# Repacking the score tiles in their PSUM banks and merging the causal-mask matmuls of the attention step

A Trainium2 kernel in raw Bass, reviewed for correctness before it was run.

## The reference

~~~python
import numpy as np
import jax
import jax.numpy as jnp
def _softmax(x, axis=-1):
    return jax.nn.softmax(x, axis=axis)
def _gelu(x):
    return jax.nn.gelu(x, approximate=True)
def _silu(x):
    return jax.nn.silu(x)
def _sigmoid(x):
    return jax.nn.sigmoid(x)
def _layernorm(x, axis=-1, eps=1e-05):
    m = jnp.mean(x, axis=axis, keepdims=True)
    v = jnp.var(x, axis=axis, keepdims=True)
    return (x - m) / jnp.sqrt(v + eps)
def _scatter_add(tgt, idx, src, axis=0):
    return tgt.at[idx].add(src)
def _segment_sum(src, seg, n):
    return jax.ops.segment_sum(src, seg, n)
kernel_name = 'mk_vit_tower_cls_d1_tok_img1024_r4_9a590f'
def setup_inputs(seed: int=0):
    np.random.seed(seed)
    _w = jnp.asarray
    def _rec_inputs():
        import jax
        import jax.numpy as jnp
        _rk = jax.random.key(seed)
        x = -0.000125008 + 0.999885 * jax.random.normal(jax.random.fold_in(_rk, 1), (16, 512, 256, 4), jnp.float32)
        cls_tok = 0.02 * jax.random.normal(jax.random.fold_in(_rk, 5), (1, 1, 256), jnp.float32)
        return (x, cls_tok)
    x, cls_tok = _rec_inputs()
    def _L0_tok_setup():
        import jax, jax.numpy as jnp
        import numpy as np
        key = jax.random.key(seed)
        k1, k2, k3 = jax.random.split(key, 3)
        B, H, I, O, Dp1 = (4, 512, 256, 256, 4)
        x = jax.random.normal(k1, (B, H, I, Dp1), dtype=jnp.float32)
        weight = 0.1 * jax.random.normal(k2, (O, Dp1), dtype=jnp.float32)
        weighted_sum = 0.1 * jax.random.normal(k3, (O, I), dtype=jnp.float32)
        return {'x': x, 'weight': weight, 'weighted_sum': weighted_sum}
    _L0_tok_all = _L0_tok_setup()
    _L0_tok_in = {k: v for k, v in _L0_tok_all.items() if k in ('weight', 'weighted_sum')}
    del _L0_tok_all
    def _L0_attn_setup():
        import jax, jax.numpy as jnp
        import numpy as np
        import math
        D_MODEL, D_C, D_R, NH = (256, 128, 32, 16)
        HD = D_MODEL // NH
        B, T = (2, 512)
        def _rope_tables(T, d_R):
            inv_freq = 1.0 / 10000.0 ** (jnp.arange(0, d_R, 2, dtype=jnp.float32) / d_R)
            t = jnp.arange(T, dtype=jnp.float32)
            freqs = jnp.outer(t, inv_freq)
            return (jnp.cos(freqs), jnp.sin(freqs))
        def _rotary_apply(x, cos, sin):
            d = x.shape[-1]
            x1, x2 = (x[..., :d // 2], x[..., d // 2:])
            return jnp.concatenate([x1 * cos - x2 * sin, x2 * cos + x1 * sin], axis=-1)
        key = jax.random.key(seed)
        ks = jax.random.split(key, 8)
        s = lambda fan_in: 1.0 / math.sqrt(fan_in)
        return {'x': jax.random.normal(ks[0], (B, T, D_MODEL), jnp.float32), 'W_kv_down': jax.random.normal(ks[1], (D_MODEL, D_C), jnp.float32) * s(D_MODEL), 'W_k_up': jax.random.normal(ks[2], (D_C, D_MODEL), jnp.float32) * s(D_C), 'W_v_up': jax.random.normal(ks[3], (D_C, D_MODEL), jnp.float32) * s(D_C), 'W_q': jax.random.normal(ks[4], (D_MODEL, D_MODEL), jnp.float32) * s(D_MODEL), 'W_q_rope': jax.random.normal(ks[5], (D_MODEL, D_R), jnp.float32) * s(D_MODEL), 'W_k_rope': jax.random.normal(ks[6], (D_C, D_R), jnp.float32) * s(D_C), 'W_o': jax.random.normal(ks[7], (D_MODEL, D_MODEL), jnp.float32) * s(D_MODEL)}
    _L0_attn_all = _L0_attn_setup()
    _L0_attn_in = {k: v for k, v in _L0_attn_all.items() if k in ('W_kv_down', 'W_k_up', 'W_v_up', 'W_q', 'W_q_rope', 'W_k_rope', 'W_o')}
    del _L0_attn_all
    def _L0_ffn_setup():
        import jax, jax.numpy as jnp
        import numpy as np
        EPS = 1e-08
        def _ternary_linear(x, w):
            alpha = jnp.mean(jnp.abs(w))
            w_t = jnp.sign(w) * (jnp.abs(w) > 0.5 * alpha).astype(w.dtype)
            w_q = w + jax.lax.stop_gradient(w_t - w)
            d = x.shape[-1]
            rms = jnp.sqrt(jnp.sum(x * x, axis=-1, keepdims=True)) / jnp.sqrt(jnp.asarray(d, x.dtype))
            x_norm = x / (rms + EPS)
            return jnp.einsum('bsd,fd->bsf', x_norm, w_q)
        key = jax.random.key(seed)
        k1, k2, k3 = jax.random.split(key, 3)
        d_model, d_ff = (256, 1024)
        B, S = (4, 1024)
        x = jax.random.normal(k1, (B, S, d_model), dtype=jnp.float32)
        w_up = jax.random.normal(k2, (d_ff, d_model), dtype=jnp.float32) * 0.02
        w_down = jax.random.normal(k3, (d_model, d_ff), dtype=jnp.float32) * 0.02
        return {'x': x, 'w_up': w_up, 'w_down': w_down}
    _L0_ffn_all = _L0_ffn_setup()
    _L0_ffn_in = {k: v for k, v in _L0_ffn_all.items() if k in ('w_up', 'w_down')}
    del _L0_ffn_all
    return {'x': x, 'cls_tok': cls_tok, 'L0_tok_weight': _L0_tok_in['weight'], 'L0_tok_weighted_sum': _L0_tok_in['weighted_sum'], 'L0_attn_W_kv_down': _L0_attn_in['W_kv_down'], 'L0_attn_W_k_up': _L0_attn_in['W_k_up'], 'L0_attn_W_v_up': _L0_attn_in['W_v_up'], 'L0_attn_W_q': _L0_attn_in['W_q'], 'L0_attn_W_q_rope': _L0_attn_in['W_q_rope'], 'L0_attn_W_k_rope': _L0_attn_in['W_k_rope'], 'L0_attn_W_o': _L0_attn_in['W_o'], 'L0_ffn_w_up': _L0_ffn_in['w_up'], 'L0_ffn_w_down': _L0_ffn_in['w_down']}
def reference(x, cls_tok, L0_tok_weight, L0_tok_weighted_sum, L0_attn_W_kv_down, L0_attn_W_k_up, L0_attn_W_v_up, L0_attn_W_q, L0_attn_W_q_rope, L0_attn_W_k_rope, L0_attn_W_o, L0_ffn_w_up, L0_ffn_w_down):
    import jax
    import jax.numpy as jnp
    def _L0_tok_ref(x, weight, weighted_sum):
        import jax, jax.numpy as jnp
        import numpy as np
        return jnp.einsum('bhid,oi,od->bho', x, weighted_sum, weight)
    def _L0_attn_ref(x, W_kv_down, W_k_up, W_v_up, W_q, W_q_rope, W_k_rope, W_o):
        import jax, jax.numpy as jnp
        import numpy as np
        import math
        D_MODEL, D_C, D_R, NH = (256, 128, 32, 16)
        HD = D_MODEL // NH
        B, T = (2, 512)
        def _rope_tables(T, d_R):
            inv_freq = 1.0 / 10000.0 ** (jnp.arange(0, d_R, 2, dtype=jnp.float32) / d_R)
            t = jnp.arange(T, dtype=jnp.float32)
            freqs = jnp.outer(t, inv_freq)
            return (jnp.cos(freqs), jnp.sin(freqs))
        def _rotary_apply(x, cos, sin):
            d = x.shape[-1]
            x1, x2 = (x[..., :d // 2], x[..., d // 2:])
            return jnp.concatenate([x1 * cos - x2 * sin, x2 * cos + x1 * sin], axis=-1)
        Bb, Tt, _ = x.shape
        cos, sin = _rope_tables(Tt, D_R)
        cos = cos[None]
        sin = sin[None]
        c_kv = x @ W_kv_down
        k_rope = _rotary_apply(c_kv @ W_k_rope, cos, sin)
        k = (c_kv @ W_k_up).reshape(Bb, Tt, NH, HD)
        v = (c_kv @ W_v_up).reshape(Bb, Tt, NH, HD)
        q = (x @ W_q).reshape(Bb, Tt, NH, HD)
        q_rope = _rotary_apply(x @ W_q_rope, cos, sin)
        scale = math.sqrt(HD + D_R)
        scores = jnp.einsum('bqhd,bkhd->bhqk', q, k)
        scores = scores + jnp.einsum('bqr,bkr->bqk', q_rope, k_rope)[:, None]
        scores = scores / scale
        causal = jnp.triu(jnp.ones((Tt, Tt), dtype=bool), k=1)
        scores = jnp.where(causal[None, None], -jnp.inf, scores)
        w = jax.nn.softmax(scores, axis=-1)
        attn = jnp.einsum('bhqk,bkhd->bqhd', w, v).reshape(Bb, Tt, D_MODEL)
        return attn @ W_o
    def _L0_ffn_ref(x, w_up, w_down):
        import jax, jax.numpy as jnp
        import numpy as np
        EPS = 1e-08
        def _ternary_linear(x, w):
            alpha = jnp.mean(jnp.abs(w))
            w_t = jnp.sign(w) * (jnp.abs(w) > 0.5 * alpha).astype(w.dtype)
            w_q = w + jax.lax.stop_gradient(w_t - w)
            d = x.shape[-1]
            rms = jnp.sqrt(jnp.sum(x * x, axis=-1, keepdims=True)) / jnp.sqrt(jnp.asarray(d, x.dtype))
            x_norm = x / (rms + EPS)
            return jnp.einsum('bsd,fd->bsf', x_norm, w_q)
        h = jax.nn.gelu(_ternary_linear(x, w_up), approximate=False)
        return _ternary_linear(h, w_down)
    h = _L0_tok_ref(x, L0_tok_weight, L0_tok_weighted_sum)
    h = jnp.concatenate([jnp.broadcast_to(cls_tok, (h.shape[0], 1, h.shape[2])), h], axis=1)
    h = h + _L0_attn_ref(_layernorm(h, axis=-1), L0_attn_W_kv_down, L0_attn_W_k_up, L0_attn_W_v_up, L0_attn_W_q, L0_attn_W_q_rope, L0_attn_W_k_rope, L0_attn_W_o)
    h = h + _L0_ffn_ref(_layernorm(h, axis=-1), L0_ffn_w_up, L0_ffn_w_down)
    return h
_drawn_inputs = setup_inputs
def setup_inputs(seed=0):
    import zlib
    import numpy as np
    out = dict(_drawn_inputs(seed))
    spreads = {}
    factors = {}
    for name, (base, spread) in spreads.items():
        noise = np.random.default_rng([zlib.crc32(name.encode()), seed]).standard_normal(out[name].shape)
        drawn = base * np.exp(spread * noise) if base else spread * noise
        out[name] = jnp.asarray(drawn.astype(out[name].dtype))
    for name, factor in factors.items():
        out[name] = (out[name] * factor).astype(out[name].dtype)
    return out
~~~

## The kernel before

This version passed the check below.

Parts that the change does not touch are left out, as marked.

~~~python
from contextlib import ExitStack
import concourse.bass as bass
from concourse import mybir
F32 = mybir.dt.float32
F32R = mybir.dt.float32r
BF16 = mybir.dt.bfloat16
ALU = mybir.AluOpType
ACT = mybir.ActivationFunctionType
AX_X = mybir.AxisListType.X
P = 128
LN_EPS = 1e-5
RMS_EPS = 1e-8
MASKED = -1e30
def constant_layout(head_count, tokens):
    widths = {"identity": P, "causal": P, "fold": 64, "select": 2, "head_of": 2 * head_count,
              "ones": P, "powers": 8, "rope": tokens}
    at, first = {}, 0
    for name, width in widths.items():
        at[name] = (first, width)
        first += width
    return at, first
def vit_tower_kernel(nc, x, cls_tok, tok_weight, tok_sum, w_kv_down, w_k_up, w_v_up, w_q,
                     w_q_rope, w_k_rope, w_o, w_ffn_up, w_ffn_down, constants, out):
    B, T, _, DIN = x.shape
    D = cls_tok.shape[2]
    DC = w_kv_down.shape[1]
    DR = w_q_rope.shape[1]
    FF = w_ffn_up.shape[0]
    H = 16
    HD = D // H
    TT = T // P
    FT = D // P
    KT = D * DIN // P
    GT = FF // P
    HALF = DR // 2
    GH = 4
    NG = H // GH
    SCALE = float(HD + DR) ** -0.5
    CONTENT = 3 * HD
    ROWS = CONTENT + DR
    CROSS = 2 * DR + 2
    LAG = 3
    VW = HD + 1
    OW = 32
    RING = 2
    at, n_const = constant_layout(H, T)
    PAIRS = TT // 2
    XU = KT // 2
    GU = GT // 2
    S_AT = {0: (0, 0), 2: (0, P), 3: (1, 0), 1: (2, 0)}
    PT_AT = {0: (0, 0), 1: (1, 0), 3: (1, 3 * P), 2: (2, 0)}
    S_ORDER = (0, 2, 3, 1)
    PT_UNITS = (512, 512, 256)
    PW = sum(PT_UNITS)
    ctx = ExitStack()
    with ctx:
        def sb(name, shape, dt=F32):
            return ctx.enter_context(nc.sbuf_tensor(name, shape, dt))
        def sem(name):
            return ctx.enter_context(nc.semaphore(name))
        bank = [ctx.enter_context(nc.psum_tensor(f"bank{n}", [P, 512], F32)) for n in range(8)]
        const = sb("const", [P, n_const])
        def table(name):
            first, width = at[name]
            return const[:, first:first + width]
        ident = table("identity")
        ones = table("ones")
        powers = table("powers").rearrange("p (k i) -> p k i", k=2)
        ident_b = sb("ident_b", [P, P], BF16)
        causal_b = sb("causal_b", [P, P], BF16)
        tok_hi = sb("tok_hi", [P, KT, D], F32R)
        tok_lo = sb("tok_lo", [P, KT, D], F32R)
        widths = {"kv_down": FT * DC, "k_up": D, "v_up": D, "q": FT * D, "o": FT * D,
                  "rot_q": FT * P, "rot_k": P}
        w_at, n_w = {}, 0
        for name, width in widths.items():
            w_at[name] = n_w
            n_w += width
        w_hi = sb("w_hi", [P, n_w], F32R)
        w_lo = sb("w_lo", [P, n_w], F32R)
        up_T = sb("up_T", [P, FT, FF], F32R)
        down_T = sb("down_T", [P, GT, D], F32R)
        k0_hi = sb("k0_hi", [P, FT, H], F32R)
        k0_lo = sb("k0_lo", [P, FT, H], F32R)
        k0_rope = sb("k0_rope", [P, H])
        v0_all = sb("v0_all", [P, D])
        def weight(half, name, tile, width, first, count):
            a = w_at[name] + tile * width + first
            return half[:, a:a + count]
        x_in = sb("x_in", [P, TT, D * DIN])
        xT_hi = sb("xT_hi", [P, RING, T], F32R)
# ... lines 92 to 100 left out
        qk = sb("qk", [P, 2, 2, FT, T], F32R)
        q_stack = sb("q_stack", [P, 2 * GH, T], F32R)
        k_stack = sb("k_stack", [P, 2 * GH, T], F32R)
        prod = sb("prod", [P, T])
        rope = sb("rope", [2 * DR, 2, T], F32R)
# ... lines 106 to 146 left out
        scratch = nc.dram_tensor("qk_scratch", [2, 2, 2, FT, P, T], F32, kind="Internal").ap()
        rope_scratch = nc.dram_tensor("rope_scratch", [2, 2, DR, 2, T], F32, kind="Internal").ap()
# ... lines 149 to 198 left out
        numbers = sorted(s.num for s in cleared)
        assert numbers == list(range(numbers[0], numbers[0] + len(numbers)))
        HALVES = ((0, 0), (1, 0), (0, 1))
        w_half = (w_hi, w_lo)
        x_tiles = x.rearrange("b (i p) c d -> b p i (c d)", p=P)
        out_tiles = out[:, 1:T + 1, :].rearrange("b (i p) n -> b p i n", p=P)
        SETUP_UNITS = 4 + 8
        N_WEIGHTS = 13
        with nc.Block() as block:
# ... lines 208 to 247 left out
            def _(dve):
# ... lines 249 to 260 left out
                nc.vector.tensor_reduce(tiny[:, 0:1], up_raw, AX_X, ALU.add,
                                        apply_absolute_value=True)
                nc.vector.tensor_reduce(tiny[:, 1:2], down_raw, AX_X, ALU.add,
                                        apply_absolute_value=True).then_inc(s_abs, 1)
                nc.vector.tensor_copy(ident_b[:, :], ident)
                nc.vector.tensor_copy(causal_b[:, :], table("causal"))
                for j in range(2):
                    nc.vector.tensor_copy(
                        k_cross[2 * DR:CROSS, j, :],
                        table("select")[2 * DR:CROSS, j:j + 1].broadcast_to([2, T]))
                a, k = w_at["rot_q"], w_at["rot_k"]
                nc.vector.memset(k_rope_twice, 0.0)
# ... lines 273 to 282 left out
                nc.vector.tensor_copy(k_rope_twice[:, 0:2 * DR].rearrange("p (r n) -> p r n", r=2),
                                      sk.unsqueeze(1).broadcast_to([P, 2, DR]))
                nc.vector.tensor_copy(rk[:, DR + HALF:2 * DR], sk[:, 0:HALF]).then_inc(s_weight_raw, 1)
                dve.wait_ge(s_total, 1)
                link(nc.vector.tensor_scalar(tiny[:, 2:4], bank[7][:, 0:2], 1.0 / (D * FF), 0.5,
                                             ALU.mult, ALU.mult))
                link(nc.vector.tensor_scalar(tiny[:, 4:6], tiny[:, 2:4], -1.0, None, ALU.mult))
                for n, w in enumerate((up_raw, down_raw)):
                    link(nc.vector.tensor_scalar(above, w, tiny[:, 2 + n:3 + n], None, ALU.is_gt))
                    last = nc.vector.scalar_tensor_tensor(
# ... lines 293 to 307 left out
                def raise_base(values):
                    for n, (value, eps) in enumerate(values):
                        last = nc.vector.tensor_scalar(base[0:1, n, 0:1], value, eps, None, ALU.add)
                    last.then_inc(s_setup_base, 1)
                    raised[0] += 1
                    dve.wait_ge(s_setup_root, raised[0])
                def norm_row(src, dst, rms):
# ... lines 315 to 324 left out
                    nc.vector.tensor_scalar(dst, src, moments[0:1, 0, 0:1], scale,
                                            ALU.subtract, ALU.mult).then_inc(s_cls_dve, 1)
                norm_row(row[0:1, 0, :], row[0:1, 2, :], False)
                dve.wait_ge(s_cls_pe, 1)
                nc.vector.tensor_copy(tiny[:, 8:10], bank[7][:, 8:10]).then_inc(s_cls_dve, 1)
# ... lines 330 to 343 left out
                nc.vector.tensor_copy(k0_rope[:, :],
                                      tiny[:, 13:14].broadcast_to([P, H])).then_inc(s_cls_dve, 1)
                dve.wait_ge(s_cls_pe, 4)
                nc.vector.tensor_copy(v0_all[:, :], bank[6][:, 0:D])
                link(nc.vector.tensor_tensor(row[0:1, 1, :], bank[6][0:1, 256:512], row[0:1, 0, :],
                                             ALU.add))
                norm_row(row[0:1, 1, :], row[0:1, 2, :], True)
                dve.wait_ge(s_cls_pe, 5)
                nc.vector.tensor_copy(tiny[:, 8:10], bank[7][:, 8:10]).then_inc(s_cls_dve, 1)
# ... lines 353 to 368 left out
            def _(act):
# ... lines 370 to 384 left out
                nc.scalar.activation(tiny[:, 48:56], bank[7][:, 48:56], ACT.Gelu).then_inc(s_cls_act, 1)
            @block.tensor
            def _(pe):
                pe.wait_ge(s_weights, 16 * N_WEIGHTS)
                pe.wait_ge(s_abs, 1)
                nc.tensor.matmul(bank[7][:, 0:2], ones, tiny[:, 0:2], start=True,
                                 stop=True).then_inc(s_total, 1)
                pe.wait_ge(s_tok_prod, 1)
                for n in range(SETUP_UNITS):
# ... lines 394 to 401 left out
                    for j in range(4):
# ... lines 403 to 408 left out
                        else:
                            gt, t = 2 * (n - 8) + j // 2, j % 2
                            src = down_raw[:, t * FF + gt * P:t * FF + gt * P + P]
                        last = nc.tensor.transpose(bank[n % 4][:, j * P:j * P + P], src, ident)
                    last.then_inc(s_setup_full, 1)
                def mm(dst, pairs):
                    for n, (a, b) in enumerate(pairs):
                        last = nc.tensor.matmul(dst, a, b, start=n == 0, stop=n == len(pairs) - 1)
                    return last
# ... lines 418 to 456 left out
        SLOTS = 3 * H
        SCHEDULE = ("f f . f f . f f . f f . f f f f "
                    "b f b f bf b f f f b fb f b f bf b "
                    "b . b . b . b . b . b . b . b b").split()
        BACK, FRONT = TT + 4 + PAIRS * (GU // 2 + 3), PAIRS * XU + 14
        assert len(SCHEDULE) == SLOTS and "".join(SCHEDULE).count("b") == BACK
        assert "".join(SCHEDULE).count("f") == FRONT
        def images(parts):
            bank_of, fill_of, read_of, before = {}, {}, {}, {}
            fills, reads = [0] * 8, [0] * 8
            def place(unit, n, own_fill=True):
                bank_of[unit], before[unit] = n, reads[n]
                fills[n] += own_fill
# ... lines 470 to 509 left out
            def place_front(k):
# ... lines 511 to 521 left out
                for unit in (("c", k), ("q", k, 0), ("q", k, 1), ("k", k, 0), ("k", k, 1),
                             ("rot", k), ("v", k, 0), ("v", k, 1), ("rope", k), ("s0", k)):
                    place_turn(unit)
                    yield
            attended = [k for k, part in enumerate(parts) if part["attend"]]
            def head_at(step):
                if 0 <= step < H * len(attended):
                    return attended[step // H], step % H
            def pair_at(step):
# ... lines 531 to 533 left out
            def steps_of(k):
                first = H * attended.index(k)
                return range(first, first + H + (LAG + 1) * (k == attended[-1]))
            for step in range(H * len(attended) + 1):
                if head_at(step):
                    place_in_turn(("s", *head_at(step), 0), 0)
                if pair_at(step):
                    place_in_turn(("m", *pair_at(step)), 0)
                if head_at(step):
                    place_in_turn(("s", *head_at(step), 1), 0)
                    place_in_turn(("s", *head_at(step), 2), 0)
                    for u in range(3):
                        place_in_turn(("sT", *head_at(step), u), 2)
            for k, part in enumerate(parts):
                if part["attend"]:
                    for g in range(NG):
                        place(("o", k, g), 7, own_fill=False)
                    for g in range(1, NG):
                        place_stack(k, g)
# ... lines 553 to 560 left out
                if part["front"]:
                    place_stack(k + 1, 0)
            nb = [sum(bool(q["back"]) for q in parts[:k]) for k in range(len(parts) + 1)]
            na = [sum(bool(q["attend"]) for q in parts[:k]) for k in range(len(parts) + 1)]
            nf = [sum(bool(q["front"]) for q in parts[:k]) for k in range(len(parts) + 1)]
            def full(*unit):
                return filled[bank_of[unit]], fill_of[unit]
# ... lines 568 to 571 left out
            def turns(back, front, k):
# ... lines 573 to 579 left out
                if not part["attend"]:
                    take("".join(SCHEDULE))
                    return
                for slot in range(3 * len(steps_of(k))):
                    if slot < SLOTS:
                        take(SCHEDULE[slot])
                    yield
            def run_parts(attend, back, front):
                for k, part in enumerate(parts):
                    slots = turns(back, front, k)
                    if part["attend"]:
# ... lines 591 to 595 left out
            with nc.Block() as block:
                @block.sync
                def _(sp):
                    def load_stack(parity, g):
                        t, first = divmod(g * GH * HD, P)
                        for w, stack, halves in ((0, q_stack, (0, 1, 0)), (1, k_stack, (0, 0, 1))):
                            for r, half in enumerate(halves):
                                sp.dma_start(
                                    stack[r * HD:(r + 1) * HD,
# ... lines 605 to 607 left out
                            if g < 2:
                                sp.dma_start(
                                    stack[CONTENT:ROWS, g * GH:(g + 1) * GH, :].bitcast(F32),
                                    rope_scratch[parity, w, :, 0:1, :].broadcast_to([DR, GH, T])
                                    ).then_inc(s_stack[g], 16)
                    def load_cross(parity):
                        for w, cross, halves in ((0, q_cross, (1, 0)), (1, k_cross, (0, 1))):
                            for n, half in enumerate(halves):
                                sp.dma_start(
                                    cross[n * DR:(n + 1) * DR, :, :].bitcast(F32),
                                    rope_scratch[parity, w, :, half:half + 1, :].broadcast_to([DR, 2, T])
                                    ).then_inc(s_cross, 16)
                    def store_rows(k, p, parity, image):
                        sp.wait_ge(s_out, PAIRS * nb[k] + p + 1)
                        sp.dma_start(out_tiles[bass.ds(image, 1), :, 2 * p:2 * p + 2, :]
                                     .rearrange("b p i n -> p (b i) n"),
                                     xn[:, 2 * p:2 * p + 2, :]).then_inc(s_stored, 16)
                    for k, part in enumerate(parts):
                        if part["attend"]:
                            if k and parts[k - 1]["attend"]:
# ... lines 628 to 670 left out
                def _(pool):
# ... lines 672 to 676 left out
                    def raise_next(k):
                        pool.wait_ge(s_base_next, nf[k] + 1)
                        nc.gpsimd.tensor_tensor(root_next[:, 0, :], base_next[:, 0, :], powers[:, 0, :],
                                                ALU.pow).then_inc(s_root_next, 1)
                    for k, part in enumerate(parts):
                        if part["front"]:
                            raise_next(k)
                        if part["back"]:
                            if na[k]:
                                pool.wait_ge(s_p0, na[k])
                            for i in range(TT):
                                nc.gpsimd.tensor_tensor(
                                    p0_v0[:, i, :].rearrange("p (n d) -> p n d", d=HD),
                                    v0_all[:, :].rearrange("p (n d) -> p n d", d=HD),
                                    p0[:, i, :].unsqueeze(2).broadcast_to([P, H, HD]),
                                    ALU.mult).then_inc(s_p0v0, 1)
                            raise_base(slice(0, TT), "back", k)
# ... lines 694 to 720 left out
                def _(act):
                    def copy(dst, src):
                        return nc.scalar.activation(dst, src, ACT.Copy)
                    def attend(k, parity, slot):
                        for step in steps_of(k):
                            slot()
                            if pair_at(step):
                                m = step // 2 - 1
# ... lines 729 to 738 left out
                            head = head_at(step - LAG)
                            for u, n in enumerate(PT_UNITS):
                                if head:
                                    at = step - LAG
# ... lines 743 to 749 left out
                                if u == 1:
                                    slot()
                            at = step - LAG - 1
                            if head_at(at) and at % GH == GH - 1:
# ... lines 754 to 757 left out
                                copy(oT[:, hd // GH, :], bank[7][:, :]).then_inc(drained[7], 1)
                            slot()
                    def features_hi(k, stage):
                        for f in range(FT):
# ... lines 762 to 843 left out
                def _(dve):
                    steps = [0]
                    def link(ins):
                        steps[0] += 1
                        ins.then_inc(s_dve, 1)
                        dve.wait_ge(s_dve, steps[0])
                    def low(dst, src, hi):
                        return nc.vector.tensor_tensor(dst, src, hi.bitcast(F32), ALU.subtract)
                    rstd = root[:, 0, :]
                    var = moments[:, :, 1]
                    def raise_base(values, cols=slice(0, TT)):
                        for n, (value, scale, eps) in enumerate(values):
                            last = nc.vector.tensor_scalar(base[:, n, cols], value, scale, eps,
                                                           ALU.mult, ALU.add)
                        last.then_inc(s_base, 1)
                    def norm(dst, src, moments, scale, i):
                        return nc.vector.tensor_scalar(dst[:, i, :], src[:, i, :], moments[:, i, 0:1],
                                                       scale[:, i:i + 1], ALU.subtract, ALU.mult)
                    def moments_of(tiles, src, stats, moments):
                        for i in tiles:
                            last = nc.vector.bn_stats(stats[:, i, :], src[:, i, :])
                        link(last)
                        for i in tiles:
                            last = nc.vector.bn_aggr(moments[:, i, :], stats[:, i, :])
                        link(last)
                    def features_lo(k, stage):
                        done = FT * (2 * nb[k] + nf[k + (stage != "fT0")] + (stage == "fT2"))
                        for f in range(FT):
                            dve.wait_ge(s_fT_hi, done + f + 1)
                            low(fT_lo[:, f, :], of(stage, k, f)[:, :], fT_hi[:, f, :]
                                ).then_inc(drained[bank_of[(stage, k, f)]], 1)
                    def p0_exponent(k, parity):
                        dve.wait_ge(s_shift, H * (na[k] + 1))
                        nc.vector.tensor_tensor(denom[:, :, :], shift[:, :, :].bitcast(F32),
                                                neg_s0[:, parity, :, :], ALU.subtract).then_inc(s_p0_in, 1)
                    def attend(k, parity, slot):
                        if nf[k]:
                            dve.wait_ge(*read("s0", k - 1))
                        for step in steps_of(k):
                            hd = step % H
                            for u, tiles in enumerate(((0, 2), (3,), (1,))):
                                if head_at(step):
                                    if u == 0 and step >= 2:
                                        dve.wait_ge(s_shift, step - 1)
                                    dve.wait_ge(*full("s", k, hd, u))
                                    for i in tiles:
                                        c = S_AT[i][1]
                                        last = nc.vector.reduce_max(
                                            row_max[:, hd % 2, i:i + 1],
                                            of("s", k, hd, u)[:, c:c + P * (i + 1)], AX_X)
                                    last.then_inc(drained[bank_of[("s", k, hd, u)]], 1)
                                    if u == 2:
                                        dve.wait_ge(*read("s", k, hd, 1))
                                        dve.wait_ge(*read("s", k, hd, 2))
                                        nc.vector.scalar_tensor_tensor(
                                            out=shift[:, :, hd], in0=row_max[:, hd % 2, :], scalar=-1.0,
                                            in1=neg_s0[:, parity, :, hd], op0=ALU.mult,
                                            op1=ALU.min).then_inc(s_shift, 1)
                                        if hd == H - 1:
                                            p0_exponent(k, parity)
                                slot()
                    def back(k, parity, image):
                        if na[k]:
                            dve.wait_ge(s_p0, na[k])
                        for i in range(TT):
                            dve.wait_ge(*full("oTok", k, i))
                            o = of("oTok", k, i)[:, :].rearrange("p (n d) -> p n d", d=OW)
                            link(nc.vector.tensor_tensor(denom[:, i, :], o[:, :, HD], p0[:, i, :], ALU.add))
                            link(nc.vector.reciprocal(recip[:, i, :], denom[:, i, :]))
                            dve.wait_ge(s_p0v0, TT * nb[k] + i + 1)
                            w = p0_v0[:, i, :].rearrange("p (n d) -> p n d", d=HD)
                            nc.vector.tensor_tensor(w, o[:, :, 0:HD], w, ALU.add
                                                    ).then_inc(drained[bank_of[("oTok", k, i)]], 1)
                            dve.wait_ge(*read("oTok", k, i))
                            if i == 0:
                                dve.wait_ge(s_stored, stored(image))
                            nc.vector.tensor_tensor(
                                xn[:, i, :].rearrange("p (n d) -> p n d", d=HD), w,
                                recip[:, i, :].unsqueeze(2).broadcast_to([P, H, HD]),
                                ALU.mult).then_inc(s_xn_b, 1)
                            yield
# ... lines 925 to 1045 left out
                    run_parts(attend, back, front)
                @block.tensor
                def _(pe):
                    fT = (fT_hi, fT_lo)
                    cT = (cT_hi, cT_lo)
                    def claim(*unit):
                        if before[unit] > 0:
                            pe.wait_ge(drained[bank_of[unit]], before[unit])
                        return bank[bank_of[unit]]
                    def product(dst, pairs):
                        for n, (lhsT, rhs) in enumerate(pairs):
                            last = nc.tensor.matmul(dst, lhsT, rhs, start=n == 0,
                                                    stop=n == len(pairs) - 1)
                        return last
                    def fill(unit, dst, pairs):
                        product(dst, pairs).then_inc(filled[bank_of[unit]], 1)
                    def from_features(name, width, first):
                        return [(weight(w_half[a], name, f, width, first, P), fT[c][:, f, :])
                                for f in range(FT) for a, c in HALVES]
                    def from_latent(name, first):
                        return [(weight(w_half[a], name, 0, 0, first, P), cT[c]) for a, c in HALVES]
                    def transpose_features(k, stage, rows, ready, count):
                        for f in range(FT):
                            claim(stage, k, f)
                        for i in range(TT):
                            pe.wait_ge(ready, count + i + 1)
                            for f in range(FT):
                                last = nc.tensor.transpose(of(stage, k, f)[:, i * P:i * P + P],
                                                           rows[:, i, f * P:f * P + P], ident)
                                if i == TT - 1:
                                    last.then_inc(filled[bank_of[(stage, k, f)]], 1)
                    def features_split(k, stage):
                        for f in range(FT):
                            pe.wait_ge(*read(stage, k, f))
                    def scores(k, hd, u):
                        g = hd // GH
                        slot = (g % 2) * GH + hd % GH
                        if u == 0 and hd % GH == 0 and (k, g) in stack_load:
                            pe.wait_ge(s_stack[g % 2], stack_load[(k, g)])
                        dst = claim("s", k, hd, u)
                        for i in (i for i in S_ORDER if S_AT[i][0] == u):
                            c, n = S_AT[i][1], P * (i + 1)
                            nc.tensor.matmul(dst[:, c:c + n], q_stack[0:ROWS, slot, i * P:i * P + P],
                                             k_stack[0:ROWS, slot, 0:n], start=True, stop=False)
                            last = nc.tensor.matmul(dst[:, c + n - P:c + n], ident_b[:, :],
                                                    causal_b[:, :], start=False, stop=True)
                        last.then_inc(filled[bank_of[("s", k, hd, u)]], 1)
                    def shift_rows(k, m):
                        pe.wait_ge(s_shift, H * na[k] + 2 * m + 2)
                        dst = claim("m", k, m)
                        for i in range(TT):
                            last = nc.tensor.matmul(dst[2 * DR:CROSS, i * P:i * P + P],
                                                    shift[:, i, 2 * m:2 * m + 2].bitcast(F32), ident,
                                                    start=True, stop=True)
                        last.then_inc(filled[bank_of[("m", k, m)]], 1)
                    def transposed_scores(k, hd, u):
                        slot = (hd // GH % 2) * GH + hd % GH
                        if u == 0 and hd == 0:
                            pe.wait_ge(s_cross, 64 * (na[k] + 1))
                        if u == 0 and hd % 2 == 0:
                            pe.wait_ge(*read("m", k, hd // 2))
                        dst = claim("sT", k, hd, u)
                        for j in (j for j in (0, 1, 3, 2) if PT_AT[j][0] == u):
                            c, n = PT_AT[j][1], T - j * P
                            keys = slice(j * P, j * P + P)
                            nc.tensor.matmul(dst[:, c:c + n], k_stack[0:ROWS, slot, keys],
                                             q_stack[0:ROWS, slot, j * P:T], start=True, stop=False)
                            nc.tensor.matmul(dst[:, c:c + n], k_cross[0:CROSS, hd % 2, keys],
                                             q_cross[0:CROSS, hd // 2 % 2, j * P:T],
                                             start=False, stop=False)
                            last = nc.tensor.matmul(dst[:, c:c + P], causal_b[:, :], ident_b[:, :],
                                                    start=False, stop=True)
                        last.then_inc(filled[bank_of[("sT", k, hd, u)]], 1)
                    def sum_values(k, parity, hd):
                        if hd % GH == 0:
                            claim("o", k, hd // GH)
                        r = OW * (hd % GH)
                        for u in range(3):
                            pe.wait_ge(*read("sT", k, hd, u))
                        for j in range(TT):
                            u, c = PT_AT[j]
                            last = nc.tensor.matmul(bank[7][r:r + OW, j * P:T],
                                                    v[:, parity, j, hd * VW:hd * VW + OW],
                                                    probs_T[:, hd % 2, 512 * u + c:512 * u + c + T - j * P],
                                                    start=j == 0, stop=j == TT - 1)
                        last.then_inc(s_pv, 1)
                    def attend(k, parity, slot):
                        for step in steps_of(k):
                            head, last_head = head_at(step - LAG), head_at(step - LAG - 1)
                            if head_at(step):
                                scores(*head_at(step), 0)
                            slot()
                            if pair_at(step):
                                shift_rows(*pair_at(step))
                            if head_at(step):
                                scores(*head_at(step), 1)
                            for u in range(2):
                                if head:
                                    transposed_scores(*head, u)
                            slot()
                            if head_at(step):
                                scores(*head_at(step), 2)
                            if head:
                                transposed_scores(*head, 2)
                            if last_head:
                                part, hd = last_head
                                if nf[part] and hd == 0:
                                    for u in range(2):
                                        pe.wait_ge(*read("v", part - 1, u))
                                sum_values(part, parts[part]["attend"][0], hd)
                            slot()
                    def back(k, parity, image):
                        if na[k]:
                            pe.wait_ge(*read("o", k - 1, NG - 1))
                        for i in range(TT):
                            dst = claim("oTok", k, i)
                            for g in range(NG):
                                last = nc.tensor.transpose(dst[:, g * P:g * P + P],
                                                           oT[:, g, i * P:i * P + P], ident)
                            last.then_inc(filled[bank_of[("oTok", k, i)]], 1)
# ... lines 1166 to 1191 left out
                        def down(p, n):
# ... lines 1193 to 1195 left out
                            for j in range(2):
                                for i in range(2):
                                    at = j * 256 + i * P
                                    for c, data in enumerate((g_hi, g_lo)):
                                        last = nc.tensor.matmul(
                                            dst[:, i * D:i * D + D], data[:, u % RING, at:at + P],
                                            down_T[:, 2 * n + j, :], start=n + j + i + c == 0,
                                            stop=n == GU - 1 and j + c == 2, skip_group_check=True)
                            last.then_inc(filled[6] if n == GU - 1 else s_down, 1)
                        for p in range(PAIRS):
# ... lines 1206 to 1224 left out
                    def front(k, parity, image):
                        def transpose_x(p, n):
                            dst = claim("xT", k, p, n)
                            for j in range(2):
                                for i in range(2):
                                    kt = 2 * n + j
                                    at = j * 256 + i * P
                                    last = nc.tensor.transpose(dst[:, at:at + P],
                                                               x_in[:, 2 * p + i, kt * P:kt * P + P], ident)
                            last.then_inc(filled[bank_of[("xT", k, p, n)]], 1)
                        def tokens(p, n):
# ... lines 1236 to 1238 left out
                            for j in range(2):
                                for i in range(2):
                                    at = j * 256 + i * P
                                    for c, (data, w) in enumerate(((xT_hi, tok_hi), (xT_hi, tok_lo),
                                                                   (xT_lo, tok_hi))):
                                        last = nc.tensor.matmul(
                                            dst[:, i * D:i * D + D], data[:, u % RING, at:at + P],
                                            w[:, 2 * n + j, :], start=n + j + i + c == 0,
                                            stop=n == XU - 1 and j == 1 and c == 2, skip_group_check=True)
                            last.then_inc(filled[6] if n == XU - 1 else s_tok_used, 1)
                        pe.wait_ge(s_x, 16 * (image + 1))
                        units = [(p, n) for p in range(PAIRS) for n in range(XU)]
                        for n, unit in enumerate(units):
                            if n >= 2:
                                tokens(*units[n - 2])
# ... lines 1254 to 1303 left out
        PER_BLOCK = 4
# ... lines 1305 to 1313 left out
_INS = ["x", "cls_tok", "L0_tok_weight", "L0_tok_weighted_sum", "L0_attn_W_kv_down", "L0_attn_W_k_up",
        "L0_attn_W_v_up", "L0_attn_W_q", "L0_attn_W_q_rope", "L0_attn_W_k_rope", "L0_attn_W_o",
        "L0_ffn_w_up", "L0_ffn_w_down"]
def shape_constants(head_count, tokens, head_dim, rope_dim):
# ... lines 1318 to 1339 left out
    put("powers", np.tile(np.repeat(np.float32([-0.5, 0.5]), 4), (P, 1)))
# ... lines 1341 to 1347 left out
def kernel(**inputs):
    import numpy as np
    import concourse.bacc as bacc
    from concourse.bass_utils import run_bass_kernel_spmd as run
    nc = bacc.Bacc("TRN2", target_bir_lowering=False, num_devices=1)
    arrays, args = {}, []
    for name in _INS:
        a = np.ascontiguousarray(inputs[name])
        arrays[f"in_{name}"] = a
        args.append(nc.dram_tensor(f"in_{name}", a.shape, mybir.dt.from_np(a.dtype), kind="ExternalInput").ap())
# ... lines 1358 to 1361 left out
    args.append(nc.dram_tensor("in_constants", c.shape, F32, kind="ExternalInput").ap())
    args.append(nc.dram_tensor("out_0", (batch, tokens + 1, dim), F32, kind="ExternalOutput").ap())
# ... lines 1364 to 1367 left out
~~~

## The change

The attention step adds the causal mask to each score tile with a small identity-by-mask matmul. This version rearranges the tiles that share a PSUM bank so that their diagonal blocks lie side by side: query tiles 2 and 0 in the plain scores, key tiles 3 and 1 in the transposed scores. One mask matmul with a broadcast moving operand then covers both diagonal blocks. That saves one TensorE instruction in each of the two shared banks per head.

~~~diff
--- before.py
+++ after.py
@@ -46,11 +46,11 @@
     at, n_const = constant_layout(H, T)
     PAIRS = TT // 2
     XU = KT // 2
     GU = GT // 2
-    S_AT = {0: (0, 0), 2: (0, P), 3: (1, 0), 1: (2, 0)}
-    PT_AT = {0: (0, 0), 1: (1, 0), 3: (1, 3 * P), 2: (2, 0)}
-    S_ORDER = (0, 2, 3, 1)
+    S_AT = {0: (0, 3 * P), 2: (0, 0), 3: (1, 0), 1: (2, 0)}
+    PT_AT = {0: (0, 0), 1: (1, P), 3: (1, 0), 2: (2, 0)}
+    S_ORDER = (2, 0, 3, 1)
     PT_UNITS = (512, 512, 256)
     PW = sum(PT_UNITS)
     ctx = ExitStack()
     with ctx:
@@ -880,9 +880,9 @@
                         if nf[k]:
                             dve.wait_ge(*read("s0", k - 1))
                         for step in steps_of(k):
                             hd = step % H
-                            for u, tiles in enumerate(((0, 2), (3,), (1,))):
+                            for u, tiles in enumerate(((2, 0), (3,), (1,))):
                                 if head_at(step):
                                     if u == 0 and step >= 2:
                                         dve.wait_ge(s_shift, step - 1)
                                     dve.wait_ge(*full("s", k, hd, u))
@@ -1082,14 +1082,18 @@
                         slot = (g % 2) * GH + hd % GH
                         if u == 0 and hd % GH == 0 and (k, g) in stack_load:
                             pe.wait_ge(s_stack[g % 2], stack_load[(k, g)])
                         dst = claim("s", k, hd, u)
-                        for i in (i for i in S_ORDER if S_AT[i][0] == u):
+                        tiles = [i for i in S_ORDER if S_AT[i][0] == u]
+                        for i in tiles:
                             c, n = S_AT[i][1], P * (i + 1)
                             nc.tensor.matmul(dst[:, c:c + n], q_stack[0:ROWS, slot, i * P:i * P + P],
-                                             k_stack[0:ROWS, slot, 0:n], start=True, stop=False)
-                            last = nc.tensor.matmul(dst[:, c + n - P:c + n], ident_b[:, :],
-                                                    causal_b[:, :], start=False, stop=True)
+                                             k_stack[0:ROWS, slot, 0:n], start=True, stop=False,
+                                             skip_group_check=True)
+                        c = S_AT[tiles[0]][1] + P * tiles[0]
+                        last = nc.tensor.matmul(dst[:, c:c + P * len(tiles)], ident_b[:, :],
+                                                causal_b[:, :].unsqueeze(1).broadcast_to([P, len(tiles), P]), start=False, stop=True,
+                                                skip_group_check=True)
                         last.then_inc(filled[bank_of[("s", k, hd, u)]], 1)
                     def shift_rows(k, m):
                         pe.wait_ge(s_shift, H * na[k] + 2 * m + 2)
                         dst = claim("m", k, m)
@@ -1104,18 +1108,21 @@
                             pe.wait_ge(s_cross, 64 * (na[k] + 1))
                         if u == 0 and hd % 2 == 0:
                             pe.wait_ge(*read("m", k, hd // 2))
                         dst = claim("sT", k, hd, u)
-                        for j in (j for j in (0, 1, 3, 2) if PT_AT[j][0] == u):
+                        tiles = [j for j in (0, 3, 1, 2) if PT_AT[j][0] == u]
+                        for j in tiles:
                             c, n = PT_AT[j][1], T - j * P
                             keys = slice(j * P, j * P + P)
                             nc.tensor.matmul(dst[:, c:c + n], k_stack[0:ROWS, slot, keys],
-                                             q_stack[0:ROWS, slot, j * P:T], start=True, stop=False)
+                                             q_stack[0:ROWS, slot, j * P:T], start=True, stop=False,
+                                             skip_group_check=True)
                             nc.tensor.matmul(dst[:, c:c + n], k_cross[0:CROSS, hd % 2, keys],
                                              q_cross[0:CROSS, hd // 2 % 2, j * P:T],
-                                             start=False, stop=False)
-                            last = nc.tensor.matmul(dst[:, c:c + P], causal_b[:, :], ident_b[:, :],
-                                                    start=False, stop=True)
+                                             start=False, stop=False, skip_group_check=True)
+                        last = nc.tensor.matmul(dst[:, 0:P * len(tiles)], causal_b[:, :],
+                                                ident_b[:, :].unsqueeze(1).broadcast_to([P, len(tiles), P]), start=False, stop=True,
+                                                skip_group_check=True)
                         last.then_inc(filled[bank_of[("sT", k, hd, u)]], 1)
                     def sum_values(k, parity, hd):
                         if hd % GH == 0:
                             claim("o", k, hd // GH)
~~~

## The check

The check is the build for the chip, then a run in the instruction-level simulator with its race detector on. The run must end, and the outputs must be finite and agree with the reference within bounds. The ways it can end:

A. it passes
B. a data race: two accesses to the same memory (SBUF, PSUM or DRAM) that nothing orders, a PSUM bank conflict among them
C. a semaphore race: a wait that different increments can meet, or an increment or clear that is not ordered with a wait and can change what the wait sees
D. deadlock or hang: instructions wait on each other for ever, whether the build finds the cycle, the simulator stops, or the run times out
E. NaN or inf turns up in an output or on the way
F. wrong values: finite, but they differ from the reference by more than the check allows
G. a read of memory that was never written or still holds another tile's data, or an access out of bounds
H. the build refuses the kernel: no space, an operand or instruction that the hardware rules do not allow, or a check of the builder such as low-precision accumulation
I. the chip stops the program with an error

## The review, before the run

**Layout.** In `S_AT`, tile 2 takes columns 0–383 and tile 0 takes 384–511 of unit 0. Their diagonal blocks are 256–383 and 384–511. `c = S_AT[2][1] + P*2 = 256` with width 256 hits both. Units 1 and 2 give c = 384 and c = 128, which match the old positions.

In `PT_AT`, unit 1 holds tile 3 at 0–127 and tile 1 at 128–511. The diagonal blocks are 0–127 and 128–255, which `dst[:, 0:256]` covers. `sum_values` reads through `PT_AT`, and the DVE maxima read through `S_AT`, so both consumers follow. `PT_UNITS` still fits. No overlap or overrun was found.

**Semaphores.** Each unit still makes one `claim` and one `then_inc(filled[...])` on its last matmul. The DVE still increments `drained` once per plain score unit. The counts are unchanged, so no new deadlock or semaphore race appears. All the merged writes are on TensorE in program order, so no new race appears either.

**Moving operand.** `causal_b[:, :].unsqueeze(1).broadcast_to([P, len(tiles), P])` is 128 partitions by 2×128 with a zero step, against a flat 256-column output. The element counts agree. A strict shape check in the builder is a small risk.

**Accumulation bits: least trust.** The Trainium skill's PSUM page says a matmul with the first-in-group flag clears the written-bits of the whole 2 KiB bank on the quadrants it writes. It leaves the data alone. A later matmul without the flag overwrites wherever the bit is clear.

The old loop finished each tile, mask included, before the next tile's `start=True`. The new loop issues every tile's `start=True` first and the mask last. `skip_group_check=True` silences the check that would object.

The kernel already relies on the bank-wide rule. `down` and `tokens` start only on `n + j + i + c == 0`, although `i` selects two different column ranges of one bank.

Transposed scores, unit 1, tiles [3, 1]:
- Tile 3 `start=True` writes columns 0–127 and sets their bits; the cross product accumulates correctly.
- Tile 1 `start=True` on 128–511 clears all 512 columns' bits, then sets only 128–511; its cross product accumulates correctly.
- The mask matmul on 0–255 with `start=False` adds on 128–255, but overwrites 0–127.

Block (key tile 3, query tile 3) therefore becomes the bare mask: 0 where allowed, −1e30 above the diagonal. The score, the rope cross term and the shift from `q_cross` are all lost.

The exponential of 0 is 1 for every allowed key. The true value is exp(s − max), typically around e⁻³. A late query has on average 64 such keys, adding about 64 of weight. The correct total over roughly 450 keys is only about 35–40. Token rows 384–511 of every image and every head get a badly wrong softmax. The error then passes through W_o, the layernorm and the ternary FFN.

Plain scores, unit 0, tiles [2, 0]: the same fault. Tile 0's `start=True` clears tile 2's bits, so columns 256–383 become bare mask. This only feeds `row_max` and `shift`. A wrong shift mostly cancels in the softmax, and scaled scores of order 1 cannot overflow. This path is wrong but largely harmless.

Units holding a single tile are safe, because one start precedes their mask.

**NaN or unwritten reads.** Every column is written and the values stay finite. Masked entries exponentiate to 0, and the denominators stay positive.

Chances: A 5%, B 2%, C 1%, D 1%, E 2%, F 80%, G 1%, H 7%, I 1%.

Forecast: F

## The result

The version gave wrong values.

~~~text
output 0 (16, 513, 256): relative error 1.382e-01 (under 2e-2 is asked for); farthest at (6, 465, 219): 21.634065628051758 for -24.53653335571289
~~~

## The repair

A later version passed the same check. Against the failing version:

~~~diff
--- before.py
+++ after.py
@@ -1081,19 +1081,19 @@
                         g = hd // GH
                         slot = (g % 2) * GH + hd % GH
                         if u == 0 and hd % GH == 0 and (k, g) in stack_load:
                             pe.wait_ge(s_stack[g % 2], stack_load[(k, g)])
                         dst = claim("s", k, hd, u)
                         tiles = [i for i in S_ORDER if S_AT[i][0] == u]
                         for i in tiles:
                             c, n = S_AT[i][1], P * (i + 1)
                             nc.tensor.matmul(dst[:, c:c + n], q_stack[0:ROWS, slot, i * P:i * P + P],
-                                             k_stack[0:ROWS, slot, 0:n], start=True, stop=False,
+                                             k_stack[0:ROWS, slot, 0:n], start=i == tiles[0], stop=False,
                                              skip_group_check=True)
                         c = S_AT[tiles[0]][1] + P * tiles[0]
                         last = nc.tensor.matmul(dst[:, c:c + P * len(tiles)], ident_b[:, :],
                                                 causal_b[:, :].unsqueeze(1).broadcast_to([P, len(tiles), P]), start=False, stop=True,
                                                 skip_group_check=True)
                         last.then_inc(filled[bank_of[("s", k, hd, u)]], 1)
                     def shift_rows(k, m):
                         pe.wait_ge(s_shift, H * na[k] + 2 * m + 2)
                         dst = claim("m", k, m)
@@ -1108,19 +1108,20 @@
                             pe.wait_ge(s_cross, 64 * (na[k] + 1))
                         if u == 0 and hd % 2 == 0:
                             pe.wait_ge(*read("m", k, hd // 2))
                         dst = claim("sT", k, hd, u)
                         tiles = [j for j in (0, 3, 1, 2) if PT_AT[j][0] == u]
                         for j in tiles:
                             c, n = PT_AT[j][1], T - j * P
                             keys = slice(j * P, j * P + P)
                             nc.tensor.matmul(dst[:, c:c + n], k_stack[0:ROWS, slot, keys],
-                                             q_stack[0:ROWS, slot, j * P:T], start=True, stop=False,
+                                             q_stack[0:ROWS, slot, j * P:T],
+                                             start=j == tiles[0], stop=False,
                                              skip_group_check=True)
                             nc.tensor.matmul(dst[:, c:c + n], k_cross[0:CROSS, hd % 2, keys],
                                              q_cross[0:CROSS, hd // 2 % 2, j * P:T],
                                              start=False, stop=False, skip_group_check=True)
                         last = nc.tensor.matmul(dst[:, 0:P * len(tiles)], causal_b[:, :],
                                                 ident_b[:, :].unsqueeze(1).broadcast_to([P, len(tiles), P]), start=False, stop=True,
                                                 skip_group_check=True)
                         last.then_inc(filled[bank_of[("sT", k, hd, u)]], 1)
                     def sum_values(k, parity, hd):
~~~

## Which parts matter

Each of these was run through the same check:

- only the part of the repair at lines 1090 to 1090 (from `k_stack[0:ROWS, slot, 0:n], start=True, stop=False,`) of the failing version: gave wrong values, as before
- only the part of the repair at lines 1117 to 1117 (from `q_stack[0:ROWS, slot, j * P:T], start=True, stop=False,`) of the failing version: passed the check

## Why

The fault lies in the order of the `start=True` matmuls within a shared bank. The new `transposed_scores` runs both tiles' products first and adds one mask matmul for both at the end.

Unit 1 of the transposed scores holds key tiles 3 and 1, so `tiles` is [3, 1]. With `PT_AT` giving tile 3 column 0 and tile 1 column 128, the order is:

1. Tile 3 starts with `start=True` on columns 0–127. The bank's written-bits are cleared, then set on 0–127. Its `k_cross` product adds.
2. Tile 1 starts with `start=True` on columns 128–511. The Trainium skill's PSUM page says such a matmul clears the bits over the whole 2 KiB bank on the quadrants it writes, and leaves the data. Tile 3's bits go clear. Only 128–511 are set again.
3. The mask matmul runs on `dst[:, 0:P * len(tiles)]`, columns 0–255, with `start=False`. It adds on 128–255, where the bits are set. It overwrites 0–127, where they are clear.

The block of key tile 3 against query tile 3 is left holding only the mask. Its scores, rope cross terms and shift are gone. Every allowed key there contributes exp(0) = 1 in place of its own weight, so the softmax of queries 384–511 is wrong in every head.

These queries become output rows 385–512, because the tokens are stored in `out[:, 1:T + 1, :]`. The farthest error reported, at `(6, 465, 219)`, is in that range. All values stay finite, so the tool reports only a relative error of 1.382e-01 against 2e-2.

The same mistake is in `scores`, unit 0, tiles [2, 0]. Tile 0's start clears tile 2's bits, and the mask overwrites columns 256–383. There the damage reaches only `row_max` and, through it, `shift`. The shift enters the exponent of every key of a row through the cross rows, and `p0_exponent` uses the same `shift`. It therefore largely cancels in the softmax.

The code before the change also used two starts in one bank. Each tile's chain, mask included, was finished before the next start, so clearing the bits cost nothing.

The repair's `start=j == tiles[0]` removes the failure. Tile 3's start clears the bank once. Tile 1's first matmul then finds clear bits on 128–511 and overwrites. Afterwards every column's bit is set and the mask adds everywhere. This is a cure, since the arithmetic itself changes.

The runs of parts decide between the two lines. The change at line 1117 alone passed. The change at line 1090 alone still gave wrong values. `start=i == tiles[0]` in `scores` corrects a real error in the row maxima, but this check does not need it.

The new column layout, `S_ORDER`, the reordered maxima, the broadcast mask operand and `skip_group_check=True` all remain in the version that passed. None of them is the fault.

Not settled: whether the check would have refused the failing version without `skip_group_check=True` (not run), and whether the wrong shift could overflow an exponential on inputs with much larger scores (not run).

## On a chip

Yes. The Trainium skill's PSUM page reports, as measured on trn2, that one group's start clears another group's bits in the same bank and quadrant, so that the later matmul overwrites the partial sum and no error is raised; a chip would silently return wrong values in the same rows. This rests on that page, not on a chip run of this kernel.

## The review in hindsight

The review was right. The deciding step was to follow the written-bits through unit 1 matmul by matmul: "Tile 1 `start=True` on 128–511 clears all 512 columns' bits, then sets only 128–511". The mask therefore "overwrites 0–127".

It also ranked the two places correctly. It called the plain-score path "wrong but largely harmless" because only the shift depends on it, and the runs of parts agree.

Three details were looser than the rest. That `skip_group_check=True` silences a check "that would object" is shown by no line or run. The weights "e⁻³" and "35–40" are guesses about the score distribution. In the transposed block the −1e30 entries lie below the diagonal, since keys are the rows there and `causal_b` is the stationary operand. None of this changed the forecast.

## What to carry to other kernels

When matmuls that share a PSUM bank are reordered or merged, list them in issue order and track the written-bits of each column range and quadrant. A start clears the bits of the whole bank on its quadrants, so an accumulation still open on other columns of that bank in those quadrants is overwritten by its next matmul. Where all the tiles write the same quadrants and their accumulations are open together, put the start on the first matmul issued in the bank and on no later tile; later tiles on disjoint columns then find clear bits and overwrite. A quadrant that the first start does not write needs a start of its own, as the heads in `sum_values` have. Before a second start in the same bank and quadrants, check that the first tile's chain there is complete.
